# Relational graph convolution with loop weight, edge messages and layer normalization

A Trainium2 kernel in raw Bass, and a series of changes to it. Each change is traced through the code, then its result is given.

PE transposes node rows or gathered source rows into `xt_ps`, ACT copies them to SBUF, DVE forms a low-order remainder from slot `HOLD` on, and PE multiplies by the loop weight (main slots) or a relation weight (message slots) into a rotating set of `y_ps` banks. `schedule` fixes the order of main, message and fix slots, and `bank` and `freed_by` give each product its PSUM bank and the slot whose readers PE must wait for. Main products are normalized by ACT and stored; message products are moved to SBUF and scattered to `message_rows` by Pool. The fix phase loads windows of message rows, sums rows of equal destination by a matmul into `f_tile`, adds the stored node rows, normalizes them and scatters them back to `out`. Explicit semaphores order all engines, and a branch behind `repair_flag` recomputes the result when the edge lists fail their check.

## The inputs

The reference program's inputs, by name, type and shape:

~~~text
x: float32 [50000, 256]
src: int32 [12500]
dst: int32 [12500]
edge_type_8: int32 [12500]
L0_gnn_weight: float32 [8, 256, 256]
L0_gnn_h_bias: float32 [256]
L0_gnn_loop_weight: float32 [256, 256]
~~~

## The kernel

This version passes the check below. Parts that the changes do not touch are left out, as marked.

~~~python
from contextlib import ExitStack
import numpy as np
import concourse.bass as bass
from concourse import mybir
ALU = mybir.AluOpType
ACT = mybir.ActivationFunctionType
F32 = mybir.dt.float32
F32R = mybir.dt.float32r
F16 = mybir.dt.float16
I32 = mybir.dt.int32
AX_X = mybir.AxisListType.X
P = 128
SKIP = 1 << 20
EPS = 1e-5
RUN = P - 1
XT_RING = 4
Y_RING = 6
BLOCK_RING = 4
ROWS_RING = 6
OUT_RING = 3
FIX_RING = 16
WINDOW_RING = 8
GROUP = 7
HOLD = 8
PAUSE = 8
TAIL = 8
STORE_LATE = 6
def schedule(mains, messages, fixes):
    slots = [("m", m, None) for m in range(HOLD + 6)]
    m = HOLD + 6
    with_f = fixes - TAIL
    blocks = (mains - m - PAUSE - with_f) // 2
    done = 0
    for g in range(messages):
        slots.append(("g", g, None))
        while done < (g + 1) * blocks // messages:
            slots += [("m", m, None), ("m", m + 1, None)]
            m += 2
            done += 1
    while m < mains - with_f:
        slots.append(("m", m, None))
        m += 1
    f = 0
    while m < mains:
        slots.append(("m", m, f))
        m += 1
        f += 1
    while f < fixes:
        slots.append(("-", None, f))
        f += 1
    return slots
def gnn_layernorm_kernel(nc, x, src, dst, rel, weight, bias, loop_weight, out):
    N, D = x.shape
    E = src.shape[0]
    R = weight.shape[0]
    KT = D // P
    C = float(np.float32(0.5) ** np.float32(0.5))
    EC = -(-E // P)
    EROWS, EREST = E // EC, E % EC
    MT = (E + R * (P - 1)) // P
    MPAIRS = -(-MT // 2)
    MTP = 2 * MPAIRS
    FT = -(-E // RUN)
    FTP = FT + FT % 2
    GROUPS = EC // GROUP
    assert GROUPS * GROUP == EC
    BROWS = 4 * P
    BLOCKS = -(-N // BROWS)
    LAST_P = (N - (BLOCKS - 1) * BROWS) // 4
    assert (BLOCKS - 1) * BROWS + 4 * LAST_P == N and KT == 2
    MAIN = 2 * BLOCKS
    COLS = 4 * BLOCKS
    slots = schedule(MAIN, MPAIRS, FT)
    PAIRS = MAIN + MPAIRS
    assert all(slots[q][0] != "-" for q in range(PAIRS))
    m_at = {n: q for q, (k, n, _) in enumerate(slots) if k == "m"}
    g_at = {n: q for q, (k, n, _) in enumerate(slots) if k == "g"}
    f_at = {f: q for q, (_, _, f) in enumerate(slots) if f is not None}
    block_end = {m_at[2 * b + 1]: b for b in range(BLOCKS)}
    HELD = HOLD // 2
    LISTS_AT = HOLD + 4
    LISTS_DONE = LISTS_AT + 6
    FGROUPS = -(-FT // 4)
    group_end = {f_at[min(4 * n + 3, FT - 1)]: n for n in range(FGROUPS)}
    def splits(q):
        return max(0, q - HOLD)
    bank, freed_by = [], []
    last_use = {0: -6, 1: -5, 2: -4, 3: HOLD - 0.6, 4: HOLD - 0.5, 5: LISTS_DONE - 0.5}
    for q in range(PAIRS):
        usable = range(3) if q < HOLD else range(5) if q < LISTS_DONE else range(6) if q < f_at[0] - 6 else range(4)
        b = min(usable, key=lambda k: last_use[k])
        bank.append(b)
        freed_by.append(last_use[b])
        last_use[b] = q
    f_freed_by = [last_use[4], last_use[5]]
    WINDOWS = 10
    CHUNKS = FTP // WINDOWS
    assert CHUNKS * WINDOWS == FTP and CHUNKS % 2 == 0 and WINDOWS <= 4 * BLOCK_RING
    UNIT = 8
    UNITS = -(-FTP // UNIT)
    KEYS = 1 + UNITS * UNIT * RUN + 1
    MROWS = FTP * RUN + 1
    AHEAD = 12
    def blocks_for(i):
        s = g_at[MPAIRS - ROWS_RING + i // 2] - 8 if i < AHEAD else f_at[4 * (i // 4) - AHEAD + 3] - 4
        return max(b + 1 for e, b in block_end.items() if e <= s)
    EARLY = FT - 5
    EARLY_STEP = BROWS * (blocks_for(EARLY - 1) - blocks_for(AHEAD - 1)) // (EARLY - AHEAD)
    EARLY_ROW = min(BROWS * blocks_for(i) - EARLY_STEP * i for i in range(EARLY))
    message_rows = nc.dram_tensor("message_rows", (MROWS, D), F32).ap()
    padded_dst = nc.dram_tensor("padded_dst", (KEYS,), I32).ap()
    with ExitStack() as ctx:
        def sb(name, shape, dt):
            return ctx.enter_context(nc.sbuf_tensor(name, shape, dt))
        def sem(name):
            return ctx.enter_context(nc.semaphore(name))
        w_rel_high = sb("w_rel_high", [P, R * KT * D], F32R)
        w_rel_low = sb("w_rel_low", [P, R * KT * D], F32R)
        w_rel = sb("w_rel", [P, R * KT * D], F32)
        w_main = sb("w_main", [P, KT * D], F32)
        w_high = sb("w_high", [P, KT * D], F32R)
        w_low = sb("w_low", [P, KT * D], F32R)
        x_in = sb("x_in", [P, BLOCK_RING, 4, D], F32)
# ... lines 124 to 138 left out
        bias_rows = sb("bias_rows", [P, 2 * D], F32R)
        src_at = sb("src_at", [P, MTP], I32)
        edge_at = sb("edge_at", [P, MTP], I32)
        fix_at = sb("fix_at", [P, FTP], I32)
        row_key = sb("row_key", [P, FTP], F32)
        w_offset = sb("w_offset", [1, MTP], I32)
        no_edge = sb("no_edge", [P, COLS], F32)
        stats = sb("stats", [P, 8, 4, 6], F32)
        mean_var = sb("mean_var", [P, 8, 4, 2], F32)
# ... lines 148 to 169 left out
        lane_of = keys[:, :, :, :].rearrange("p a b d -> p (a b d)")[:, 0:2 * GROUP * P].bitcast(F32).rearrange("p (c l) -> p c l", l=P)
        tile_of = gathered[:, :, :].rearrange("p a d -> p (a d)")[:, 0:2 * GROUP * 2 * MTP].rearrange("p (c v m) -> p c v m", v=2, m=MTP)
        column_of = sb("column_of", [P, 2 * GROUP, COLS + 2], F16)
        xt_full = message_out[:, :, :].rearrange("p (a t) d -> p a (t d)", t=2)
        lo_of = y_fix[:, :, :].rearrange("p a d -> p (a d)")[:, 0:32 * P].bitcast(F16).rearrange("p (c l) -> p c l", l=P)
# ... lines 175 to 178 left out
        def scratch(n, dt=F32):
            a = work[:, at[0]:at[0] + n]
            at[0] += n
            assert at[0] <= work.shape[1], at
            return a if dt == F32 else a.bitcast(dt)
        rel_i, src_i, dst_i, pos_i, hi_i, lo_i, e1_i, node_i = (scratch(EC, I32) for _ in range(8))
        rel_f, pos_f, hi_f, lo_f, e1_f, dead, src_f, node_lo, node_hi = (scratch(EC) for _ in range(9))
# ... lines 186 to 188 left out
        riota = scratch(R)
        iota_i = scratch(P, I32)
        iota_f = scratch(P)
        lane_iota = scratch(P // 2).bitcast(F16)
        column_i = scratch(COLS + 2, I32)
        column_f = scratch(COLS + 2)
        edges_diff = running[:, 0:COLS]
        rel_ge = placed[:, 0:MTP * (R - 1)]
        rel_n = scratch(MTP)
        empty = scratch(MTP)
        key_i, next_i = (onehot[:, i * P:(i + 1) * P].bitcast(I32) for i in range(2))
        key_f, next_f, key_eq, key_at = (onehot[:, i * P:(i + 1) * P] for i in range(2, 6))
        w_mean = scratch(2 * KT)
        xt_ps = [ctx.enter_context(nc.psum_tensor(f"xt_ps{i}", [P, 2 * D], F32)) for i in range(2)]
        y_ps = [ctx.enter_context(nc.psum_tensor(f"y_ps{i}", [P, 2 * D], F32)) for i in range(Y_RING)]
        flag_ps, sorted_ps, misc_ps = y_ps[3][:, 0:COLS + 2], y_ps[4][:, 0:2 * MTP], y_ps[5]
        rel_in = sem("rel_in")
        src_in = sem("src_in")
        dst_in = sem("dst_in")
        rel_weights_in = sem("rel_weights_in")
        bias_in = sem("bias_in")
        loop_in = sem("loop_in")
        pads_out = sem("pads_out")
        keys_in = sem("keys_in")
        pool_consts = sem("pool_consts")
        dve_consts = sem("dve_consts")
        dve_step = sem("dve_step")
        counts_ready = sem("counts_ready")
        counts_summed = sem("counts_summed")
        nodes_ready = sem("nodes_ready")
        lo_built = sem("lo_built")
        columns_built = sem("columns_built")
        flag_grouped = sem("flag_grouped")
        flags_ready = sem("flags_ready")
        masks_sorted = sem("masks_sorted")
        group_sorted = sem("group_sorted")
        list_ready = sem("list_ready")
        offsets_ready = sem("offsets_ready")
        keys_ready = sem("keys_ready")
# ... lines 228 to 230 left out
        flag_ready = sem("flag_ready")
        fix_lists_ready = sem("fix_lists_ready")
        w_ready = sem("w_ready")
        scale_made = sem("scale_made")
# ... lines 235 to 241 left out
        product = sem("product")
        raw_moved = sem("raw_moved")
        message_moved = sem("message_moved")
        scattered = [sem(f"scattered{i}") for i in range(OUT_RING)]
        stats_done = sem("stats_done")
# ... lines 247 to 249 left out
        scale_ready = sem("scale_ready")
        normed = sem("normed")
        held_stats = sem("held_stats")
        held_moments = sem("held_moments")
# ... lines 254 to 296 left out
        chunk_used = sem("chunk_used")
        def wait(eng, s, value):
            if value > 0:
                eng.wait_ge(s, value)
        def past(eng, s):
            eng.sem_inc(s, 1)
        def block_parts(b):
            return P if b < BLOCKS - 1 else LAST_P
        def block_rows(table, b):
            return table[b * BROWS:b * BROWS + 4 * block_parts(b), :].rearrange("(p t) d -> p t d", t=4)
        def lane_mask(c):
            if c < 64:
                return lo_of[:, c, :]
            return lo_of_more[:, c - 64, :] if c < 96 else lo_of_last[:, c - 96, :]
        def group_columns(k):
            return [(k * GROUP + i, (k % 2) * GROUP + i) for i in range(GROUP)]
        def message_tiles(j):
            return [t for t in range(2) if 2 * j + t < MT]
        def gathers_done(j):
            return 16 * sum(len(message_tiles(i)) for i in range(j % ROWS_RING, j + 1, ROWS_RING))
        def scatters_done(j):
            return 16 * sum(len(message_tiles(i)) for i in range(j % OUT_RING, j + 1, OUT_RING))
        def group_tiles(n):
            return range(4 * n, min(4 * n + 4, FT))
        def fix_gathers(n):
            return 16 * sum(len(group_tiles(i)) for i in range(n % 4, n + 1, 4))
        def ln_slot(b):
            return 4 + b if b < HELD else b % 4
        def y_tile(m, t):
            return y_out[:, (m // 2) % BLOCK_RING, 2 * (m % 2) + t, :]
        def product_tile(q, t):
            return y_ps[bank[q]][:, t * D:(t + 1) * D]
        def f_tile(i):
            return y_ps[4 + i % 2][:, 0:D]
        def at_slot(s):
            return slots[s] if 0 <= s < len(slots) else ("-", None, None)
        PART = R * KT * D // 8
        WINDOWS_AT = g_at[MPAIRS - 1] + 6
        message_chunk = [buffer[:, :, :, :].rearrange("p b t d -> p (b t) d") for buffer in (x_in, y_out)]
        masks = [w_rel[:, b * WINDOWS * P:(b + 1) * WINDOWS * P].rearrange("p (j m) -> p j m", m=P) for b in range(2)]
        repair_y = y_fix[:, 0, :]
        repair_xt = xt_full[:, 0, :]
        def startup(step_f, step_s, step_m):
            m = 0
            for k in range(GROUPS + 4):
                if k < GROUPS:
                    step_f(k)
                if 1 <= k <= HOLD:
                    step_m(k - 1)
                if k >= 4:
                    step_s(k - 4)
        def needs_repair(eng):
            eng.wait_ge(flag_ready, 1)
            return eng.value_load(repair_flag[0:1, 0:1], min_val=0, max_val=1 << 20) > 0
        block = ctx.enter_context(nc.Block())
        @block.sync
        def _(sp):
            def load_block(b):
                sp.dma_start(x_in[0:block_parts(b), b % BLOCK_RING, :, :], block_rows(x, b)).then_inc(x_loaded[b % BLOCK_RING], 16)
            def store_block(b):
                if b < HELD:
                    sp.wait_ge(held_normed, 2 * b + 2)
                else:
                    sp.wait_ge(normed, 2 * (b - HELD) + 2)
                sp.dma_start(block_rows(out, b), y_out[0:block_parts(b), b % BLOCK_RING, :, :]).then_inc(stored[b % BLOCK_RING], 16)
            sp.wait_ge(dve_consts, 4)
# ... lines 363 to 385 left out
            def load_keys(u):
                sp.dma_start(keys[:, u % 2, :, 1:P], padded_dst[u * UNIT * RUN + 1:(u + 1) * UNIT * RUN + 1].rearrange("(t k) -> t k", k=RUN).partition_broadcast(P)).then_inc(keys_loaded[u % 2], 16)
            def load_window(i):
                sp.dma_start(message_in[:, i % WINDOW_RING, :], message_rows[i * RUN:i * RUN + P, :]).then_inc(message_loaded[i % WINDOW_RING], 16)
            for s in range(len(slots) + STORE_LATE):
# ... lines 391 to 409 left out
                if f is not None:
                    if f + 6 < FT:
                        wait(sp, f_product, f - 1)
                        load_window(f + 6)
                    if f % UNIT == UNIT - 1 and f // UNIT + 2 < UNITS:
# ... lines 415 to 432 left out
        def _(pool):
# ... lines 434 to 437 left out
            nc.gpsimd.iota(e1_i[:, :], [[1, EC]], base=1, channel_multiplier=EC).then_inc(pool_consts, 1)
            nc.gpsimd.iota(column_i[:, :], [[1, COLS + 2]], base=-1, channel_multiplier=0).then_inc(pool_consts, 1)
            nc.gpsimd.memset(ones[:, :], 1.0).then_inc(pool_consts, 1)
            nc.gpsimd.memset(ident[:, :], 0.0).then_inc(pool_consts, 1)
# ... lines 442 to 445 left out
            nc.gpsimd.affine_select(out=upper[:, :], in_=ones[:, :], compare_op=ALU.is_gt, fill=0.0, base=0,
                                    pattern=[[1, P]], channel_multiplier=-1).then_inc(pool_consts, 1)
            nc.gpsimd.iota(early_bound_i[:, :], [[0, 1]], base=EARLY_ROW, channel_multiplier=EARLY_STEP).then_inc(bound_made, 1)
            pool.wait_ge(bound_made, 1)
            nc.gpsimd.tensor_copy(early_bound[:, :], early_bound_i[:, :]).then_inc(bound_made, 1)
# ... lines 451 to 453 left out
            def gather(j):
                for t in message_tiles(j):
                    c = 2 * j + t
                    nc.gpsimd.indirect_dma_start(gathered[:, c % (2 * ROWS_RING), :], None, x,
                                                 bass.IndirectOffsetOnAxis(ap=src_at[:, c:c + 1], axis=0),
                                                 bounds_check=N - 1, oob_is_err=False).then_inc(rows_gathered[j % ROWS_RING], 16)
            def scatter(j):
                for t in message_tiles(j):
                    c = 2 * j + t
                    nc.gpsimd.indirect_dma_start(message_rows, bass.IndirectOffsetOnAxis(ap=edge_at[:, c:c + 1], axis=0),
                                                 message_out[:, c % (2 * OUT_RING), :], None,
                                                 bounds_check=MROWS - 1, oob_is_err=False).then_inc(scattered[j % OUT_RING], 16)
            held = [0] * BLOCK_RING
            def wait_stored(blocks):
                for i in range(BLOCK_RING):
                    n = (blocks - 1 - i) // BLOCK_RING + 1
                    if n > held[i]:
                        pool.wait_ge(stored[i], 16 * n)
                        held[i] = n
            def gather_fix(i):
                blocks = blocks_for(i) if i < EARLY else BLOCKS
                rows = min(N, blocks * BROWS)
                wait_stored(blocks)
                nc.gpsimd.indirect_dma_start(y_fix[:, i % FIX_RING, :], None, out[0:rows, :],
                                             bass.IndirectOffsetOnAxis(ap=fix_at[:, i:i + 1], axis=0),
                                             bounds_check=rows - 1, oob_is_err=False).then_inc(fix_gathered[(i // 4) % 4], 16)
            def scatter_fix(i):
                nc.gpsimd.indirect_dma_start(out, bass.IndirectOffsetOnAxis(ap=fix_at[:, i:i + 1], axis=0),
                                             y_fix[:, i % FIX_RING, :], None,
                                             bounds_check=N - 1, oob_is_err=False).then_inc(fix_scattered[(i // 4) % 4], 16)
            pool.wait_ge(list_ready, 2)
            for j in range(ROWS_RING):
                gather(j)
            early_fix = 0
            for j in range(MPAIRS):
# ... lines 489 to 491 left out
                else:
                    if early_fix == 0:
                        pool.wait_ge(fix_lists_ready, 2)
                        pool.wait_ge(flags_ready, 2)
                    for i in range(early_fix, early_fix + 2):
                        gather_fix(i)
                    early_fix += 2
                pool.wait_ge(message_moved, j + 1)
                scatter(j)
            assert early_fix == AHEAD
# ... lines 502 to 528 left out
        def _(dve):
            steps = [0]
            def link(ins):
                steps[0] += 1
                ins.then_inc(dve_step, 1)
                dve.wait_ge(dve_step, steps[0])
# ... lines 535 to 563 left out
            def build_lanes(k):
                for c in range(k * GROUP, (k + 1) * GROUP):
                    last = nc.vector.tensor_scalar(lane_mask(c), lane_iota[:, :], node_lo[:, c:c + 1], None, ALU.is_equal)
                last.then_inc(lo_built, 1)
# ... lines 568 to 611 left out
            def build_sort(k):
                if k >= 2:
                    dve.wait_ge(group_sorted, k - 1)
                for c, slot in group_columns(k):
                    nc.vector.tensor_scalar(lane_of[:, slot, :], iota_f[:, :], lo_f[:, c:c + 1], None, ALU.is_equal)
                    nc.vector.tensor_scalar(tile_of[:, slot, 0, :], iota_f[:, 0:MTP], hi_f[:, c:c + 1], src_f[:, c:c + 1], ALU.is_equal, ALU.mult)
                    last = nc.vector.tensor_scalar(tile_of[:, slot, 1, :], iota_f[:, 0:MTP], hi_f[:, c:c + 1], e1_f[:, c:c + 1], ALU.is_equal, ALU.mult)
                last.then_inc(masks_sorted, 1)
# ... lines 620 to 633 left out
            dve.wait_ge(group_sorted, GROUPS)
            nc.vector.tensor_copy(src_at[:, :], sorted_ps[:, 0:MTP]).then_inc(list_ready, 1)
            link(nc.vector.tensor_scalar(empty[:, :], sorted_ps[:, MTP:2 * MTP], 0.0, float(SKIP), ALU.is_equal, ALU.mult))
            nc.vector.tensor_tensor(edge_at[:, :], sorted_ps[:, MTP:2 * MTP], empty[:, :], ALU.add).then_inc(list_ready, 1)
            def low(q):
                if q >= PAIRS or q < HOLD:
                    return
                dve.wait_ge(copied, q + 1)
                nc.vector.tensor_tensor(xt_low[:, q % XT_RING, :], xt_ps[q % 2][:, :], xt_high[:, q % XT_RING, :].bitcast(F32), ALU.subtract).then_inc(low_done, 1)
            def take_stats(m):
                b = m // 2
                wait(dve, moments, b - 3 - HELD)
                dve.wait_ge(product, m_at[m] + 1)
                for t in range(2):
                    last = nc.vector.bn_stats(stats[:, ln_slot(b), 2 * (m % 2) + t, :], product_tile(m_at[m], t))
                last.then_inc(stats_done, 1)
            def take_held_stats(m):
                dve.wait_ge(raw_moved, m + 1)
                for t in range(2):
                    last = nc.vector.bn_stats(stats[:, ln_slot(m // 2), 2 * (m % 2) + t, :], y_tile(m, t))
                last.then_inc(held_stats, 1)
            def aggregate(b):
                slot = ln_slot(b)
                dve.wait_ge(stats_done, 2 * (b - HELD) + 2)
                for i in range(4):
                    last = nc.vector.bn_aggr(mean_var[:, slot, i, :], stats[:, slot, i, :])
                last.then_inc(moments, 1)
                dve.wait_ge(moments, b - HELD + 1)
                nc.vector.tensor_tensor(masked[:, slot, :], mean_var[:, slot, :, 1], no_edge[:, 4 * b:4 * b + 4], ALU.mult).then_inc(masked_ready, 1)
            def aggregate_held(b):
                slot = ln_slot(b)
                dve.wait_ge(held_stats, 2 * b + 2)
                for i in range(4):
                    last = nc.vector.bn_aggr(mean_var[:, slot, i, :], stats[:, slot, i, :])
                last.then_inc(held_moments, 1)
                dve.wait_ge(held_moments, b + 1)
                nc.vector.tensor_tensor(masked[:, slot, :], mean_var[:, slot, :, 1], no_edge[:, 4 * b:4 * b + 4], ALU.mult).then_inc(held_masked, 1)
            def reciprocals(b):
                dve.wait_ge(std_ready, b - HELD + 1)
                wait(dve, normed, 2 * (b - HELD - 3))
                nc.vector.reciprocal(rstd[:, ln_slot(b), :], std[:, ln_slot(b), :]).then_inc(scale_ready, 1)
            def reciprocals_held(b):
                dve.wait_ge(held_std, b + 1)
                nc.vector.reciprocal(rstd[:, ln_slot(b), :], std[:, ln_slot(b), :]).then_inc(held_scale, 1)
            def same_keys(i):
                if i == 0 or i % UNIT == 0:
                    dve.wait_ge(keys_filled, i // UNIT + 1)
                wait(dve, f_product, i - WINDOW_RING + 1)
                nc.vector.tensor_scalar(same[:, i % WINDOW_RING, :], keys[:, (i // UNIT) % 2, i % UNIT, :], row_key[:, i:i + 1], None, ALU.is_equal).then_inc(same_built, 1)
            def add_rows(i):
                dve.wait_ge(fix_gathered[(i // 4) % 4], fix_gathers(i // 4))
                dve.wait_ge(f_product, i + 1)
                wait(dve, carried, min(i + 1, FT - 1))
                y = y_fix[:, i % FIX_RING, :]
                nc.vector.scalar_tensor_tensor(out=y, in0=y, scalar=raw_scale[:, 0:1], in1=f_tile(i), op0=ALU.mult, op1=ALU.add).then_inc(f_summed, 1)
            def fix_take_stats(i):
                dve.wait_ge(f_summed, i + 1)
                n = i // 4
                nc.vector.bn_stats(fix_stats[:, n % 2, i % 4, :], y_fix[:, i % FIX_RING, :]).then_inc(f_stats, 1)
            def fix_aggregate(n):
                dve.wait_ge(f_stats, group_tiles(n)[-1] + 1)
                for k in range(len(group_tiles(n))):
                    last = nc.vector.bn_aggr(fix_mean_var[:, n % 2, k, :], fix_stats[:, n % 2, k, :])
                last.then_inc(f_moments, 1)
            def fix_reciprocals(n):
                size = len(group_tiles(n))
                dve.wait_ge(f_std, n + 1)
                wait(dve, f_normed, 4 * (n - 1))
                nc.vector.reciprocal(fix_rstd[:, n % 2, 0:size], fix_std[:, n % 2, 0:size]).then_inc(f_rstd, 1)
            def fix_shifts(n):
                size = len(group_tiles(n))
                dve.wait_ge(f_rstd, n + 1)
                nc.vector.scalar_tensor_tensor(out=fix_shift[:, n % 2, 0:size], in0=fix_mean_var[:, n % 2, 0:size, 0], scalar=-1.0, in1=fix_rstd[:, n % 2, 0:size],
                                               op0=ALU.mult, op1=ALU.mult).then_inc(f_scale, 1)
            def prepare_lists(k):
# ... lines 709 to 726 left out
                if k == 3:
                    dve.wait_ge(keys_turned, 1)
                    link(nc.vector.tensor_scalar(disorder[:, :], misc_ps[:, 384:385], 0.5, float(SKIP), ALU.is_gt, ALU.mult))
                    nc.vector.tensor_copy(repair_flag[:, :], disorder[0:1, :]).then_inc(flag_ready, 1)
                    nc.vector.tensor_copy(row_key[:, :], misc_ps[:, 128:128 + FTP]).then_inc(fix_lists_ready, 1)
                    nc.vector.tensor_scalar(fix_at[:, :], misc_ps[:, 256:256 + FTP], disorder[:, 0:1], None, ALU.add).then_inc(fix_lists_ready, 1)
            low(HOLD)
            low(HOLD + 1)
            nc.vector.tensor_copy(column_f[:, :], flag_ps).then_inc(flags_ready, 1)
            dve.wait_ge(flags_ready, 1)
            link(nc.vector.tensor_tensor(edges_diff[:, :], column_f[:, 1:COLS + 1], column_f[:, 0:COLS], ALU.subtract))
            nc.vector.tensor_scalar(no_edge[:, :], edges_diff[:, :], 0.5, None, ALU.is_lt).then_inc(flags_ready, 1)
            dve.wait_ge(flags_ready, 2)
            take_held_stats(0)
            take_held_stats(1)
# ... lines 742 to 783 left out
                    def then(ins, k):
                        ins.then_inc(repair_chain, 1)
                        dve.wait_ge(repair_chain, i * 9 + k)
                        past(dve, dve_past)
# ... lines 788 to 821 left out
        def _(act):
            def copy_xt(q):
                if q >= PAIRS:
                    return
                act.wait_ge(turned, q + 1)
                if q < HOLD:
                    wait(act, product, q - OUT_RING + 1)
                    to = xt_full[:, q % OUT_RING, :]
                else:
                    wait(act, product, q - XT_RING + 1)
                    to = xt_high[:, q % XT_RING, :]
                nc.scalar.activation(to, xt_ps[q % 2][:, :], ACT.Copy).then_inc(copied, 1)
            def flag_group(k):
                wait(act, flag_grouped, k - 1)
                for c, slot in group_columns(k):
                    last = nc.scalar.activation(column_of[:, slot, :], column_f[:, :], ACT.Sign, bias=node_hi[:, c:c + 1])
                last.then_inc(columns_built, 1)
            def raw_move(m):
                copy_xt(m + 2)
                act.wait_ge(product, m + 1)
                nc.scalar.activation(y_out[:, m // 2, 2 * (m % 2):2 * (m % 2) + 2, :], y_ps[bank[m]][:, :].rearrange("p (t d) -> p t d", t=2), ACT.Copy).then_inc(raw_moved, 1)
            def split_high(k):
                act.wait_ge(rel_weights_in, 16)
                at_part = slice(k * PART, (k + 1) * PART)
                nc.scalar.activation(w_rel_high[:, at_part], w_rel[:, at_part], ACT.Copy).then_inc(rel_high, 1)
            def deviation(b):
                slot = ln_slot(b)
                act.wait_ge(masked_ready, b - HELD + 1)
                nc.scalar.activation(std[:, slot, :], masked[:, slot, :], ACT.Sqrt, bias=eps[:, 0:1]).then_inc(std_ready, 1)
            def deviation_held(b):
                slot = ln_slot(b)
                act.wait_ge(held_masked, b + 1)
                nc.scalar.activation(std[:, slot, :], masked[:, slot, :], ACT.Sqrt, bias=eps[:, 0:1]).then_inc(held_std, 1)
            def norm(m):
                b = m // 2
                act.wait_ge(scale_ready, b - HELD + 1)
                if m % 2 == 0:
                    act.wait_ge(stored[b % BLOCK_RING], 16 * (b // BLOCK_RING))
                for t in range(2):
                    i = 2 * (m % 2) + t
                    last = nc.scalar.activation(y_tile(m, t), product_tile(m_at[m], t), ACT.Copy, scale=rstd[:, ln_slot(b), i:i + 1])
                last.then_inc(normed, 1)
            def norm_held(m):
                b = m // 2
                act.wait_ge(held_scale, b + 1)
                for t in range(2):
                    i = 2 * (m % 2) + t
                    last = nc.scalar.activation(y_tile(m, t), y_tile(m, t), ACT.Copy, scale=rstd[:, ln_slot(b), i:i + 1])
                last.then_inc(held_normed, 1)
            def move_message(q, j):
                act.wait_ge(product, q + 1)
                if j >= OUT_RING:
                    act.wait_ge(scattered[j % OUT_RING], scatters_done(j - OUT_RING))
                slot = j % OUT_RING
                nc.scalar.activation(message_out[:, 2 * slot:2 * slot + 2, :], y_ps[bank[q]][:, :].rearrange("p (t d) -> p t d", t=2),
                                     ACT.Copy, scale=C).then_inc(message_moved, 1)
            def carry(i):
                if i + 1 >= FT:
                    return
                act.wait_ge(message_loaded[(i + 1) % WINDOW_RING], 16 * ((i + 1) // WINDOW_RING + 1))
                act.wait_ge(f_product, i + 1)
                nc.scalar.activation(message_in[0:1, (i + 1) % WINDOW_RING, :], f_tile(i)[0:1, :], ACT.Copy).then_inc(carried, 1)
            def fill_keys(u):
                act.wait_ge(keys_loaded[u % 2], 16 * (u // 2 + 1))
                nc.scalar.activation(keys[:, u % 2, :, 0], keys[:, u % 2, :, RUN], ACT.Copy).then_inc(keys_filled, 1)
            def fix_deviation(n):
                size = len(group_tiles(n))
                act.wait_ge(f_moments, n + 1)
                nc.scalar.activation(fix_std[:, n % 2, 0:size], fix_mean_var[:, n % 2, 0:size, 1], ACT.Sqrt, bias=eps[:, 0:1]).then_inc(f_std, 1)
            def fix_norm(i):
                n = i // 4
                act.wait_ge(f_scale, n + 1)
                y = y_fix[:, i % FIX_RING, :]
                nc.scalar.activation(y, y, ACT.Identity, scale=fix_rstd[:, n % 2, i % 4:i % 4 + 1], bias=fix_shift[:, n % 2, i % 4:i % 4 + 1]).then_inc(f_normed, 1)
# ... lines 896 to 903 left out
            for s in range(HOLD, len(slots) + 8):
# ... lines 905 to 911 left out
                copy_xt(s + 2)
                if f is not None:
                    carry(f)
                if HOLD + 2 <= s < 2 * HOLD + 2:
# ... lines 916 to 922 left out
                for late in (3, 4):
                    if s - late in group_end:
                        for i in list(group_tiles(group_end[s - late]))[2 * (late - 3):2 * (late - 2)]:
                            fix_norm(i)
                if s == f_at[0] - 5:
                    fill_keys(0)
                if f is not None and f % UNIT == 2 and f // UNIT + 1 < UNITS and (f // UNIT + 1) * UNIT < FT:
                    fill_keys(f // UNIT + 1)
            with act.If(needs_repair(act)):
# ... lines 932 to 943 left out
        def _(pe):
            def turn(q):
                if q >= PAIRS:
                    return
                kind, n, _ = slots[q]
                parts = P
                if kind == "m":
                    b = n // 2
                    parts = block_parts(b)
                    pe.wait_ge(x_loaded[b % BLOCK_RING], 16 * (b // BLOCK_RING + 1))
                    rows = [x_in[0:parts, b % BLOCK_RING, 2 * (n % 2) + t, :] for t in range(2)]
                else:
                    pe.wait_ge(rows_gathered[n % ROWS_RING], gathers_done(n))
                    rows = [gathered[:, (2 * n + t) % (2 * ROWS_RING), :] for t in range(2)]
                wait(pe, copied, q - 1)
                wait(pe, low_done, splits(q - 1))
                for t in range(2):
                    for k in range(KT):
                        at_column = t * D + k * P
                        last = nc.tensor.transpose(xt_ps[q % 2][:, at_column:at_column + parts], rows[t][:, k * P:(k + 1) * P], ident[0:parts, 0:parts])
                last.then_inc(turned, 1)
            def wait_freed(u):
                kind, n, _ = slots[u]
                if kind == "g":
                    pe.wait_ge(message_moved, n + 1)
                elif u < HOLD:
                    pe.wait_ge(raw_moved, u + 1)
                else:
                    pe.wait_ge(normed, n - HOLD + 1)
            def multiply(q, offsets):
                kind = slots[q][0]
                held = q < HOLD
                if freed_by[q] in (HOLD - 0.6, HOLD - 0.5):
                    pe.wait_ge(list_ready, 2)
                    pe.wait_ge(flags_ready, 1)
                elif freed_by[q] == LISTS_DONE - 0.5:
                    pe.wait_ge(fix_lists_ready, 2)
                elif freed_by[q] >= 0:
                    wait_freed(freed_by[q])
                if kind == "m":
                    nc.tensor.matmul(y_ps[bank[q]][:, :], ones_r[:, :], bias_rows[:, :], start=True, stop=False)
                pe.wait_ge(copied, q + 1)
                if not held:
                    pe.wait_ge(low_done, splits(q) + 1)
                for t in range(2):
                    to = product_tile(q, t)
                    def part(xt, w, k, start, stop):
                        at_row = t * D + k * P
                        return nc.tensor.matmul(to, xt[:, at_row:at_row + P], w, start=start, stop=stop)
                    for k in range(KT):
                        first, end = kind == "g" and k == 0, k == KT - 1 and (kind == "g" or t == 1)
                        high, low = xt_high[:, q % XT_RING, :], xt_low[:, q % XT_RING, :]
                        ws = slice(k * D, (k + 1) * D)
                        if held:
                            last = part(xt_full[:, q % OUT_RING, :], w_main[:, ws], k, False, end)
                            continue
                        w_h, w_l = w_high, w_low
                        if kind == "g":
                            w_h, w_l = w_rel_high, w_rel_low
                            ws = bass.ds(offsets[t] + k * D, D)
                        part(high, w_l[:, ws], k, first, False)
                        part(low, w_h[:, ws], k, False, False)
                        last = part(high, w_h[:, ws], k, False, end)
                last.then_inc(product, 1)
            def fix(i):
                pe.wait_ge(message_loaded[i % WINDOW_RING], 16 * (i // WINDOW_RING + 1))
                pe.wait_ge(same_built, i + 1)
                wait(pe, carried, i)
                if i < 2:
                    wait_freed(f_freed_by[i])
                wait(pe, f_summed, i - 1)
                nc.tensor.matmul(f_tile(i), same[:, i % WINDOW_RING, :], message_in[:, i % WINDOW_RING, :], start=True, stop=True).then_inc(f_product, 1)
            def flag_group(k):
                pe.wait_ge(columns_built, k + 1)
                pe.wait_ge(lo_built, k + 1)
                for c, slot in group_columns(k):
                    last = nc.tensor.matmul(flag_ps, lane_mask(c), column_of[:, slot, :], start=c == 0, stop=c == EC - 1)
                last.then_inc(flag_grouped, 1)
            def sort_group(k):
                pe.wait_ge(masks_sorted, k + 1)
                for c, slot in group_columns(k):
                    last = nc.tensor.matmul(sorted_ps, lane_of[:, slot, :], tile_of[:, slot, :, :].rearrange("p v m -> p (v m)"), start=c == 0, stop=c == EC - 1)
                last.then_inc(group_sorted, 1)
            def first_pair(q):
                if q == 0:
                    pe.wait_ge(w_ready, 2)
                turn(q + 2)
                multiply(q, None)
# ... lines 1032 to 1034 left out
            pe.wait_ge(counts_ready, 1)
            nc.tensor.matmul(misc_ps[:, 0:R], upper[:, :], count[:, :], start=True, stop=True)
            nc.tensor.matmul(misc_ps[:, R:2 * R], ones[:, :], count[:, :], start=True, stop=True).then_inc(counts_summed, 1)
            startup(flag_group, sort_group, first_pair)
            pe.wait_ge(offsets_ready, 1)
            for s in range(HOLD, len(slots)):
                kind, n, f = slots[s]
                turn(s + 2)
                if f is not None:
                    fix(f)
                offsets = None
                if kind == "g":
                    if n == 0:
                        pe.wait_ge(rel_split, 8)
                    offsets = [pe.value_load(w_offset[0:1, 2 * n + t:2 * n + t + 1], min_val=0, max_val=(R - 1) * KT * D) for t in range(2)]
                if kind != "-":
                    multiply(s, offsets)
                if s == LISTS_AT + 2:
                    pe.wait_ge(keys_ready, 1)
                    nc.tensor.transpose(misc_ps[:, 128:128 + FTP], key_f[0:FTP, :], ident[0:FTP, 0:FTP])
                    nc.tensor.transpose(misc_ps[:, 256:256 + FTP], key_at[0:FTP, :], ident[0:FTP, 0:FTP])
                    pe.wait_ge(disorder_ready, 1)
                    nc.tensor.matmul(misc_ps[:, 384:385], ones[0:FTP, :], disorder[0:FTP, :], start=True, stop=True).then_inc(keys_turned, 1)
            with pe.If(needs_repair(pe)):
                pe.wait_ge(repair_open, 1)
                pe.sem_inc(chunk_used, 2)
                with pe.Fori(0, FTP) as i:
                    pe.wait_ge(repair_gathered, 16 * i + 16)
                    past(pe, pe_past)
                    for k in range(KT):
                        last = nc.tensor.transpose(xt_ps[0][:, k * P:(k + 1) * P], gathered[:, 0, k * P:(k + 1) * P], ident[:, :])
                    last.then_inc(repair_turned, 1)
                    pe.wait_ge(repair_copied, i + 1)
                    past(pe, pe_past)
                    to = y_ps[0][:, 0:D]
                    for k in range(KT):
                        nc.tensor.matmul(to, repair_xt[:, k * P:(k + 1) * P], w_main[:, k * D:(k + 1) * D], start=k == 0, stop=False)
                    with pe.Fori(0, CHUNKS // 2) as c:
                        for half in range(2):
# ... lines 1074 to 1080 left out
_INS = ["x", "src", "dst", "edge_type_8", "L0_gnn_weight", "L0_gnn_h_bias", "L0_gnn_loop_weight"]
def kernel(**inputs):
# ... lines 1083 to 1086 left out
    for name in _INS:
        a = np.ascontiguousarray(inputs[name])
        arrays[f"in_{name}"] = a
        args.append(nc.dram_tensor(f"in_{name}", a.shape, mybir.dt.from_np(a.dtype), kind="ExternalInput").ap())
    args.append(nc.dram_tensor("out_rows", inputs["x"].shape, F32, kind="ExternalOutput").ap())
    gnn_layernorm_kernel(nc, *args)
    r = run_bass_kernel_spmd(nc, [arrays], core_ids=[0])
    return r.results[0]["out_rows"]
~~~

## The check

Each version is built for the chip and then run in the instruction-level simulator with its race detector on. The run must end, and the outputs must be finite and agree with the reference within bounds. A version can fail by a data race (a PSUM bank conflict among them), a semaphore race, a deadlock, NaN or inf, wrong values, a read of memory that it has not written, or a refusal by the build. The simulator fills memory that was never written with NaN and refuses most reads of bytes that still belong to an earlier tile.

## Change 1, to the kernel above

~~~diff
--- before.py
+++ after.py
@@ -1009,8 +1009,6 @@
                 pe.wait_ge(message_loaded[i % WINDOW_RING], 16 * (i // WINDOW_RING + 1))
                 pe.wait_ge(same_built, i + 1)
                 wait(pe, carried, i)
-                if i < 2:
-                    wait_freed(f_freed_by[i])
                 wait(pe, f_summed, i - 1)
                 nc.tensor.matmul(f_tile(i), same[:, i % WINDOW_RING, :], message_in[:, i % WINDOW_RING, :], start=True, stop=True).then_inc(f_product, 1)
             def flag_group(k):
~~~

The change removes from fix the wait_freed call that preceded the first two matmuls into f_tile. Two things are to be checked: whether the last norm or move_message reads of y_ps[4] and y_ps[5] are complete before fix(0) and fix(1) write there, and whether the waits PE still performs, on normed, message_moved, copied and same_built, order those reads before the writes.

Write F for `f_at[0]`. From slot F - 6 on, `usable` is `range(4)`, so the last products in `y_ps[4]` and `y_ps[5]` belong to slots no later than F - 7. A main product is read by `take_stats` and by `norm`, whose `scale_ready` wait stands behind `stats_done`; a message product is read by `move_message`. The counts of `normed` and `message_moved` therefore cover the last reads.

For mains, `schedule` leaves at least eight mains (`PAUSE`) right before F. Slots F - 6 to F - 1 rotate over four banks, so `multiply(F - 1)` reuses the bank of slot F - 5 and waits for that main's `normed` count. A main at F - 7 or earlier needs a count lower by at least two. PE passes this wait before `fix(0)`.

For messages, `fix(0)` waits on `message_loaded[0]`. Window 0 comes from `message_rows`, which `scatter(j)` writes after `pool.wait_ge(message_moved, j + 1)`, and `edge_at` can send any pair's rows there. A complete window stands behind the last `move_message`, so both banks are free.

Verdict: it passes the check.

Result: the version passed the check.

## Change 2, on top of change 1

~~~diff
--- before.py
+++ after.py
@@ -14,7 +14,7 @@
 EPS = 1e-5
 RUN = P - 1
 XT_RING = 4
-Y_RING = 6
+Y_RING = 5
 BLOCK_RING = 4
 ROWS_RING = 6
 OUT_RING = 3
@@ -78,21 +78,17 @@
     f_at = {f: q for q, (_, _, f) in enumerate(slots) if f is not None}
     block_end = {m_at[2 * b + 1]: b for b in range(BLOCKS)}
     HELD = HOLD // 2
-    LISTS_AT = HOLD + 4
-    LISTS_DONE = LISTS_AT + 6
     FGROUPS = -(-FT // 4)
     group_end = {f_at[min(4 * n + 3, FT - 1)]: n for n in range(FGROUPS)}
     def splits(q):
         return max(0, q - HOLD)
-    bank, freed_by = [], []
-    last_use = {0: -6, 1: -5, 2: -4, 3: HOLD - 0.6, 4: HOLD - 0.5, 5: LISTS_DONE - 0.5}
+    bank, user = [], {}
+    freed_by = []
     for q in range(PAIRS):
-        usable = range(3) if q < HOLD else range(5) if q < LISTS_DONE else range(6) if q < f_at[0] - 6 else range(4)
-        b = min(usable, key=lambda k: last_use[k])
+        b = q % 3 if q < HOLD else (q - HOLD) % Y_RING
         bank.append(b)
-        freed_by.append(last_use[b])
-        last_use[b] = q
-    f_freed_by = [last_use[4], last_use[5]]
+        freed_by.append(user.get(b))
+        user[b] = q
     WINDOWS = 10
     CHUNKS = FTP // WINDOWS
     assert CHUNKS * WINDOWS == FTP and CHUNKS % 2 == 0 and WINDOWS <= 4 * BLOCK_RING
@@ -201,7 +197,8 @@
         w_mean = scratch(2 * KT)
         xt_ps = [ctx.enter_context(nc.psum_tensor(f"xt_ps{i}", [P, 2 * D], F32)) for i in range(2)]
         y_ps = [ctx.enter_context(nc.psum_tensor(f"y_ps{i}", [P, 2 * D], F32)) for i in range(Y_RING)]
-        flag_ps, sorted_ps, misc_ps = y_ps[3][:, 0:COLS + 2], y_ps[4][:, 0:2 * MTP], y_ps[5]
+        f_ps = ctx.enter_context(nc.psum_tensor("f_ps", [P, 512], F32))
+        flag_ps, sorted_ps, misc_ps = y_ps[3][:, 0:COLS + 2], y_ps[4][:, 0:2 * MTP], f_ps
         rel_in = sem("rel_in")
         src_in = sem("src_in")
         dst_in = sem("dst_in")
@@ -327,10 +324,11 @@
         def product_tile(q, t):
             return y_ps[bank[q]][:, t * D:(t + 1) * D]
         def f_tile(i):
-            return y_ps[4 + i % 2][:, 0:D]
+            return f_ps[:, (i % 2) * D:(i % 2 + 1) * D]
         def at_slot(s):
             return slots[s] if 0 <= s < len(slots) else ("-", None, None)
         PART = R * KT * D // 8
+        LISTS_AT = HOLD + 4
         WINDOWS_AT = g_at[MPAIRS - 1] + 6
         message_chunk = [buffer[:, :, :, :].rearrange("p b t d -> p (b t) d") for buffer in (x_in, y_out)]
         masks = [w_rel[:, b * WINDOWS * P:(b + 1) * WINDOWS * P].rearrange("p (j m) -> p j m", m=P) for b in range(2)]
@@ -683,7 +681,6 @@
             def add_rows(i):
                 dve.wait_ge(fix_gathered[(i // 4) % 4], fix_gathers(i // 4))
                 dve.wait_ge(f_product, i + 1)
-                wait(dve, carried, min(i + 1, FT - 1))
                 y = y_fix[:, i % FIX_RING, :]
                 nc.vector.scalar_tensor_tensor(out=y, in0=y, scalar=raw_scale[:, 0:1], in1=f_tile(i), op0=ALU.mult, op1=ALU.add).then_inc(f_summed, 1)
             def fix_take_stats(i):
@@ -962,24 +959,17 @@
                         at_column = t * D + k * P
                         last = nc.tensor.transpose(xt_ps[q % 2][:, at_column:at_column + parts], rows[t][:, k * P:(k + 1) * P], ident[0:parts, 0:parts])
                 last.then_inc(turned, 1)
-            def wait_freed(u):
-                kind, n, _ = slots[u]
-                if kind == "g":
-                    pe.wait_ge(message_moved, n + 1)
-                elif u < HOLD:
-                    pe.wait_ge(raw_moved, u + 1)
-                else:
-                    pe.wait_ge(normed, n - HOLD + 1)
             def multiply(q, offsets):
                 kind = slots[q][0]
                 held = q < HOLD
-                if freed_by[q] in (HOLD - 0.6, HOLD - 0.5):
-                    pe.wait_ge(list_ready, 2)
-                    pe.wait_ge(flags_ready, 1)
-                elif freed_by[q] == LISTS_DONE - 0.5:
-                    pe.wait_ge(fix_lists_ready, 2)
-                elif freed_by[q] >= 0:
-                    wait_freed(freed_by[q])
+                u = freed_by[q]
+                if u is not None:
+                    if slots[u][0] == "g":
+                        pe.wait_ge(message_moved, slots[u][1] + 1)
+                    elif u < HOLD:
+                        pe.wait_ge(raw_moved, u + 1)
+                    else:
+                        pe.wait_ge(normed, slots[u][1] - HOLD + 1)
                 if kind == "m":
                     nc.tensor.matmul(y_ps[bank[q]][:, :], ones_r[:, :], bias_rows[:, :], start=True, stop=False)
                 pe.wait_ge(copied, q + 1)
@@ -1045,6 +1035,9 @@
                     if n == 0:
                         pe.wait_ge(rel_split, 8)
                     offsets = [pe.value_load(w_offset[0:1, 2 * n + t:2 * n + t + 1], min_val=0, max_val=(R - 1) * KT * D) for t in range(2)]
+                if s == HOLD + 3:
+                    pe.wait_ge(list_ready, 2)
+                    pe.wait_ge(flags_ready, 1)
                 if kind != "-":
                     multiply(s, offsets)
                 if s == LISTS_AT + 2:
@@ -1053,6 +1046,8 @@
                     nc.tensor.transpose(misc_ps[:, 256:256 + FTP], key_at[0:FTP, :], ident[0:FTP, 0:FTP])
                     pe.wait_ge(disorder_ready, 1)
                     nc.tensor.matmul(misc_ps[:, 384:385], ones[0:FTP, :], disorder[0:FTP, :], start=True, stop=True).then_inc(keys_turned, 1)
+                if s == f_at[0] - 2:
+                    pe.wait_ge(fix_lists_ready, 2)
             with pe.If(needs_repair(pe)):
                 pe.wait_ge(repair_open, 1)
                 pe.sem_inc(chunk_used, 2)
~~~

The change shrinks Y_RING to five rotating banks, puts both f_tile halves and misc_ps in one f_ps bank, and drops the carried wait from add_rows. Two things are to be checked: whether fix, carry and add_rows never access f_ps from two engines at once, and whether the fixed waits on list_ready, flags_ready and fix_lists_ready precede the first overwrite of sorted_ps, flag_ps and misc_ps.

Two `xt_ps` and five `y_ps` banks leave the eighth bank to `f_ps`, and `f_tile(i)` is half of it. `fix(0)` raises `f_product` to 1. On ACT, `carry(0)` waits for that count, reads `f_tile(i)[0:1, :]` and raises `carried`. On DVE, `add_rows(0)` waits on `fix_gathered` and on the same `f_product` count, then reads the same half on 128 partitions. With `wait(dve, carried, min(i + 1, FT - 1))` deleted, one increment releases both reads. The Trainium skill's page "PSUM — Partial Sum Buffer" counts a ScalarE read against a VectorE read of one bank and quadrant as a collision.

A second fault is that `fix(1)` waits on `f_summed` for 0, so its write to the other half is not behind `add_rows(0)`. It needs `carried` at 1, however, while the two reads need the first `f_product` and no `carried`, so the unordered reads can be met first.

The list waits hold: slots 11 and 12 take banks 3 and 4 after the waits at `HOLD + 3` = 11, and `f_at[0] - 2` precedes `fix(0)`. The two reads of `f_ps` remain a data race.

Verdict: it fails with a data race.

Result: the version failed with a data race.

~~~text
PsumBankConflict: PSUM bank conflict (core 0): DVE READ(f_ps) and the earlier Activation READ(f_ps) both use PSUM bank 7, partitions 0-31, and nothing orders them: the earlier instruction is Activation instruction #587 and engine DVE is only synchronized with Activation instructions through #586. Two engines may not access one 2048-byte PSUM bank within the same 32-partition quadrant at the same time, reads included and whether or not their bytes overlap (here partitions 0-0 on Activation and 0-127 on DVE): the bank is one single-ported RAM per partition and the hardware does not arbitrate. On trn2 the NEFF runs to completion and NRT reports TRAINIUM_NC_ERROR_TYPE_PSUM_COLLISION (NRT_EXEC_COMPLETED_WITH_ERR, code 1004), a colliding read can return corrupted data and a colliding Activation or DVE write is mostly dropped; measured for every pairing of a PE write, an Activation read or write and a DVE read or write in one block, clean across quadrants and across banks. Order the two with a semaphore wait, or put them on different banks. (neuron-cc's scheduler fences such pairs, in a pass concourse does not run; Tile serializes the accesses to each PSUM bank.)
[cut]
~~~

## Change 3, to the kernel above

~~~diff
--- before.py
+++ after.py
@@ -1047,6 +1047,9 @@
                     if n == 0:
                         pe.wait_ge(rel_split, 8)
                     offsets = [pe.value_load(w_offset[0:1, 2 * n + t:2 * n + t + 1], min_val=0, max_val=(R - 1) * KT * D) for t in range(2)]
+                if s == HOLD + 3:
+                    pe.wait_ge(list_ready, 2)
+                    pe.wait_ge(flags_ready, 1)
                 if kind != "-":
                     multiply(s, offsets)
                 if s == LISTS_AT + 2:
@@ -1055,6 +1058,8 @@
                     nc.tensor.transpose(misc_ps[:, 256:256 + FTP], key_at[0:FTP, :], ident[0:FTP, 0:FTP])
                     pe.wait_ge(disorder_ready, 1)
                     nc.tensor.matmul(misc_ps[:, 384:385], ones[0:FTP, :], disorder[0:FTP, :], start=True, stop=True).then_inc(keys_turned, 1)
+                if s == f_at[0] - 2:
+                    pe.wait_ge(fix_lists_ready, 2)
             with pe.If(needs_repair(pe)):
                 pe.wait_ge(repair_open, 1)
                 pe.sem_inc(chunk_used, 2)
~~~

The change adds PE waits on list_ready and flags_ready at slot HOLD + 3 and on fix_lists_ready at slot f_at[0] - 2, keeping all existing waits. Two things are to be checked: whether list_ready and flags_ready reach their values without PE work queued behind the first waits, and whether fix_lists_ready reaches 2 from prepare_lists without PE work that follows slot f_at[0] - 2.

Slots 0 to 13 are mains, so at slot 11 no offsets are loaded and the new waits stand directly ahead of `multiply(11)`. Slots 8, 9 and 10 take banks 2, 0 and 1, last used by slots 5, 6 and 7. Slot 11 takes bank 3, whose `freed_by` is `HOLD - 0.6`, so `multiply(11)` itself begins with `pe.wait_ge(list_ready, 2)` and `pe.wait_ge(flags_ready, 1)`. Their sources are behind PE: every `flag_group` and `sort_group` runs in `startup`, and `low(HOLD + 1)`, ahead of the flag copy, needs `turn(9)` from `first_pair(7)`. The waits repeat existing ones.

`prepare_lists(3)` raises `fix_lists_ready` twice after `keys_turned`, which PE raises at slot `LISTS_AT + 2` = 14. From slot 18 banks 2, 0, 1, 3, 4 are taken in turn, and slot 23 takes bank 5 with `freed_by` 17.5, so `multiply(23)` waits for `fix_lists_ready` 2. `FTP` is a multiple of 20, which gives at least 9 message pairs, and `f_at[0]` is at least 14 + 9 + 8 = 31. Slot `f_at[0] - 2` follows slot 23, and its threshold has already been passed.

Verdict: it passes the check.

Result: the version passed the check.

## Change 4, on top of change 3

~~~diff
--- before.py
+++ after.py
@@ -1009,8 +1009,6 @@
                 pe.wait_ge(message_loaded[i % WINDOW_RING], 16 * (i // WINDOW_RING + 1))
                 pe.wait_ge(same_built, i + 1)
                 wait(pe, carried, i)
-                if i < 2:
-                    wait_freed(f_freed_by[i])
                 wait(pe, f_summed, i - 1)
                 nc.tensor.matmul(f_tile(i), same[:, i % WINDOW_RING, :], message_in[:, i % WINDOW_RING, :], start=True, stop=True).then_inc(f_product, 1)
             def flag_group(k):
~~~

The change removes the wait_freed call from fix, leaving the slot-based waits on list_ready, flags_ready and fix_lists_ready in place. Two things are to be checked: whether the last product in each of y_ps[4] and y_ps[5] has been read by norm or move_message before fix(0) and fix(1) write, and whether a wait that PE passes earlier, in multiply or turn, establishes that order.

The slot waits concern `flag_ps`, `sorted_ps` and `misc_ps`; products need their own order. With F for `f_at[0]`, banks 4 and 5 drop out of `usable` at slot F - 6, so their last products come from slots F - 7 or earlier. If such a slot is a message, its reader is `move_message`. `fix(0)` multiplies window 0 of `message_rows` after its `message_loaded` wait; `scatter(j)` fills those rows after `pool.wait_ge(message_moved, j + 1)`, and `edge_at` may place rows of any pair there. A complete window therefore follows every `move_message`.

If the slot is a main, `take_stats` and `norm` read it, and `norm` follows the statistics through `stats_done`, `masked_ready`, `std_ready` and `scale_ready`. The eight slots before F are mains by `PAUSE`. `multiply(F - 2)` and `multiply(F - 1)` are the fifth and sixth uses of four banks, so they call `wait_freed` on F - 6 and F - 5. Those `normed` thresholds exceed the one for any main at F - 7 or earlier. PE issues both multiplies before `fix(0)` and `fix(1)`, so the reads precede the writes.

Verdict: it passes the check.

Result: the version passed the check.

## Change 5, on top of change 1

~~~diff
--- before.py
+++ after.py
@@ -14,7 +14,7 @@
 EPS = 1e-5
 RUN = P - 1
 XT_RING = 4
-Y_RING = 6
+Y_RING = 5
 BLOCK_RING = 4
 ROWS_RING = 6
 OUT_RING = 3
@@ -78,21 +78,17 @@
     f_at = {f: q for q, (_, _, f) in enumerate(slots) if f is not None}
     block_end = {m_at[2 * b + 1]: b for b in range(BLOCKS)}
     HELD = HOLD // 2
-    LISTS_AT = HOLD + 4
-    LISTS_DONE = LISTS_AT + 6
     FGROUPS = -(-FT // 4)
     group_end = {f_at[min(4 * n + 3, FT - 1)]: n for n in range(FGROUPS)}
     def splits(q):
         return max(0, q - HOLD)
-    bank, freed_by = [], []
-    last_use = {0: -6, 1: -5, 2: -4, 3: HOLD - 0.6, 4: HOLD - 0.5, 5: LISTS_DONE - 0.5}
+    bank, user = [], {}
+    freed_by = []
     for q in range(PAIRS):
-        usable = range(3) if q < HOLD else range(5) if q < LISTS_DONE else range(6) if q < f_at[0] - 6 else range(4)
-        b = min(usable, key=lambda k: last_use[k])
+        b = q % 3 if q < HOLD else (q - HOLD) % Y_RING
         bank.append(b)
-        freed_by.append(last_use[b])
-        last_use[b] = q
-    f_freed_by = [last_use[4], last_use[5]]
+        freed_by.append(user.get(b))
+        user[b] = q
     WINDOWS = 10
     CHUNKS = FTP // WINDOWS
     assert CHUNKS * WINDOWS == FTP and CHUNKS % 2 == 0 and WINDOWS <= 4 * BLOCK_RING
@@ -201,7 +197,8 @@
         w_mean = scratch(2 * KT)
         xt_ps = [ctx.enter_context(nc.psum_tensor(f"xt_ps{i}", [P, 2 * D], F32)) for i in range(2)]
         y_ps = [ctx.enter_context(nc.psum_tensor(f"y_ps{i}", [P, 2 * D], F32)) for i in range(Y_RING)]
-        flag_ps, sorted_ps, misc_ps = y_ps[3][:, 0:COLS + 2], y_ps[4][:, 0:2 * MTP], y_ps[5]
+        f_ps = ctx.enter_context(nc.psum_tensor("f_ps", [P, 512], F32))
+        flag_ps, sorted_ps, misc_ps = y_ps[3][:, 0:COLS + 2], y_ps[4][:, 0:2 * MTP], f_ps
         rel_in = sem("rel_in")
         src_in = sem("src_in")
         dst_in = sem("dst_in")
@@ -327,10 +324,11 @@
         def product_tile(q, t):
             return y_ps[bank[q]][:, t * D:(t + 1) * D]
         def f_tile(i):
-            return y_ps[4 + i % 2][:, 0:D]
+            return f_ps[:, (i % 2) * D:(i % 2 + 1) * D]
         def at_slot(s):
             return slots[s] if 0 <= s < len(slots) else ("-", None, None)
         PART = R * KT * D // 8
+        LISTS_AT = HOLD + 4
         WINDOWS_AT = g_at[MPAIRS - 1] + 6
         message_chunk = [buffer[:, :, :, :].rearrange("p b t d -> p (b t) d") for buffer in (x_in, y_out)]
         masks = [w_rel[:, b * WINDOWS * P:(b + 1) * WINDOWS * P].rearrange("p (j m) -> p j m", m=P) for b in range(2)]
@@ -973,13 +971,14 @@
             def multiply(q, offsets):
                 kind = slots[q][0]
                 held = q < HOLD
-                if freed_by[q] in (HOLD - 0.6, HOLD - 0.5):
-                    pe.wait_ge(list_ready, 2)
-                    pe.wait_ge(flags_ready, 1)
-                elif freed_by[q] == LISTS_DONE - 0.5:
-                    pe.wait_ge(fix_lists_ready, 2)
-                elif freed_by[q] >= 0:
-                    wait_freed(freed_by[q])
+                u = freed_by[q]
+                if u is not None:
+                    if slots[u][0] == "g":
+                        pe.wait_ge(message_moved, slots[u][1] + 1)
+                    elif u < HOLD:
+                        pe.wait_ge(raw_moved, u + 1)
+                    else:
+                        pe.wait_ge(normed, slots[u][1] - HOLD + 1)
                 if kind == "m":
                     nc.tensor.matmul(y_ps[bank[q]][:, :], ones_r[:, :], bias_rows[:, :], start=True, stop=False)
                 pe.wait_ge(copied, q + 1)
@@ -1045,6 +1044,9 @@
                     if n == 0:
                         pe.wait_ge(rel_split, 8)
                     offsets = [pe.value_load(w_offset[0:1, 2 * n + t:2 * n + t + 1], min_val=0, max_val=(R - 1) * KT * D) for t in range(2)]
+                if s == HOLD + 3:
+                    pe.wait_ge(list_ready, 2)
+                    pe.wait_ge(flags_ready, 1)
                 if kind != "-":
                     multiply(s, offsets)
                 if s == LISTS_AT + 2:
@@ -1053,6 +1055,8 @@
                     nc.tensor.transpose(misc_ps[:, 256:256 + FTP], key_at[0:FTP, :], ident[0:FTP, 0:FTP])
                     pe.wait_ge(disorder_ready, 1)
                     nc.tensor.matmul(misc_ps[:, 384:385], ones[0:FTP, :], disorder[0:FTP, :], start=True, stop=True).then_inc(keys_turned, 1)
+                if s == f_at[0] - 2:
+                    pe.wait_ge(fix_lists_ready, 2)
             with pe.If(needs_repair(pe)):
                 pe.wait_ge(repair_open, 1)
                 pe.sem_inc(chunk_used, 2)
~~~

The change rotates products over five y_ps banks, places both f_tile halves and misc_ps in one f_ps bank, and replaces list-related bank waits by waits at fixed slots. Two things are to be checked: whether fix(i + 1) cannot write f_ps while add_rows(i) reads its other half, and whether the slot waits on list_ready, flags_ready and fix_lists_ready precede reuse of sorted_ps, flag_ps and misc_ps.

`f_ps` holds 512 fp32 per partition, 2048 bytes, exactly one bank; `f_tile(0)` is columns 0 to 255 and `f_tile(1)` columns 256 to 511. `add_rows(0)` on DVE waits for `f_product` 1 and `carried` 1, reads `f_tile(0)` and then raises `f_summed` to 1. `fix(1)` on PE waits for its window, `same_built` 2 and `carried` 1; `wait(pe, f_summed, i - 1)` has value 0, which `wait` skips by `if value > 0`. When `carry(0)` raises `carried` to 1, both are released: DVE reads one half while PE writes the other on the same 128 partitions.

The Trainium skill's page "PSUM — Partial Sum Buffer" states that such a collision goes by bank and quadrant, whichever bytes are touched. In the version it starts from, alternate tiles lay in `y_ps[4]` and `y_ps[5]`, so a wait two tiles back was enough.

The lists are safe. Slots 11 and 12 take banks 3 and 4 by `(q - HOLD) % Y_RING`, after the waits at slot `HOLD + 3`; the wait at `f_at[0] - 2` precedes `fix(0)`. The race is between `fix(1)` and `add_rows(0)`.

Verdict: it fails with a data race.

Result: the version failed with a data race.

~~~text
PsumBankConflict: PSUM bank conflict (core 0): PE WRITE(f_ps) and the earlier DVE READ(f_ps) both use PSUM bank 7, partitions 0-31, and nothing orders them: the earlier instruction is DVE instruction #1158 and engine PE is only synchronized with DVE instructions through #1153. Two engines may not access one 2048-byte PSUM bank within the same 32-partition quadrant at the same time, reads included and whether or not their bytes overlap (here partitions 0-127 on DVE and 0-127 on PE): the bank is one single-ported RAM per partition and the hardware does not arbitrate. On trn2 the NEFF runs to completion and NRT reports TRAINIUM_NC_ERROR_TYPE_PSUM_COLLISION (NRT_EXEC_COMPLETED_WITH_ERR, code 1004), a colliding read can return corrupted data and a colliding Activation or DVE write is mostly dropped; measured for every pairing of a PE write, an Activation read or write and a DVE read or write in one block, clean across quadrants and across banks. Order the two with a semaphore wait, or put them on different banks. (neuron-cc's scheduler fences such pairs, in a pass concourse does not run; Tile serializes the accesses to each PSUM bank.)
[cut]
~~~
